# A change to a kernel

A Trainium2 kernel in raw Bass. Each change is traced through the code before it is run; then its result is given, and at the end why.

## The inputs

From the reference program:

~~~python
kernel_name = 'mk_decoder_preln_d1_seqx_r4_8d13db'
~~~

The reference program's inputs, by name, type and shape:

~~~text
x: float32 [1, 2048, 256]
ctx_1024: float32 [1, 1601, 256]
mask_BxS2_ik0: int32 [1, 1601]
L0_attn_Wq: float32 [256, 256]
L0_attn_Wk: float32 [256, 256]
L0_attn_Wv: float32 [256, 256]
L0_xattn_Wq: float32 [256, 256]
L0_xattn_bq: float32 [256]
L0_xattn_Wk: float32 [256, 256]
L0_xattn_bk: float32 [256]
L0_xattn_Wv: float32 [256, 256]
L0_xattn_bv: float32 [256]
L0_ffn_w1: float32 [1024, 256]
L0_ffn_conv_w: float32 [1024, 1, 3]
L0_ffn_conv_b: float32 [1024]
L0_ffn_w2: float32 [256, 1024]
~~~

## The kernel

This version passes the check below. Parts that the changes do not touch are left out, as marked.

~~~python
from contextlib import ExitStack
import numpy as np
import concourse.bass as bass
from concourse import mybir
P = 128
T = 2048
D = 256
TILES = T // P
CH = D // P
S2 = 1601
KT = (S2 + P - 1) // P
LAST = S2 - (KT - 1) * P
H = 16
W = D // H
F = 1024
FT = F // P
BANK = 512
QB = T // BANK
HG = 4
GROUPS = H // HG
# ... lines 21 to 28 left out
C_ROW = MASK_ROW + 2
ROWS = C_ROW + 2
HALF_ROWS = 64
PAIRS = H // 2
EXPONENT = 0x7F800000
GAIN = 256.0
# ... lines 35 to 39 left out
FP16 = mybir.dt.float16
# ... lines 41 to 43 left out
AX = mybir.AxisListType
def keys_in(kt):
    return LAST if kt == KT - 1 else P
class Steps:
    def __init__(self, engine, sem):
        self.engine, self.sem, self.n = engine, sem, 0
# ... lines 50 to 55 left out
    def then(self, instruction):
        self.need(self.mark(instruction))
class Map:
    def __init__(self, nc, start, end):
        self.nc, self.at, self.end = nc, start, end
    def copy_from_here(self, end=None):
        return Map(self.nc, self.at, self.end if end is None else end)
    def place(self, name, shape, dt=F32):
        size = 2 if dt in (FP16, BF16) else 4
        for n in shape[1:]:
            size *= n
        offset = self.at
        self.at = offset + (size + 31) // 32 * 32
        assert self.at <= self.end, (name, self.at, self.end)
        return self.nc.alloc_sbuf_tensor_at(name, shape, dt, offset=offset)
# ... lines 71 to 74 left out
        self.values = area.place("values_sb", [P, KT, H, 2 * W])
        self.q_at = area.at
# ... lines 77 to 98 left out
def build(nc, x, ctx_in, mask, wa, wx, bx, w1, w2, cw, cb, cos, sin, out):
    with ExitStack() as whole:
        def sem(name):
            return whole.enter_context(nc.semaphore(name))
        top = nc.sbuf_usable_end // 32 * 32
        area = Map(nc, (nc.sbuf_base + 31) // 32 * 32, top)
# ... lines 105 to 108 left out
        ident_b = area.place("ident_b", [P, P], BF16)
        ident_h = area.place("ident_h", [P, P], FP16)
        ones_f = area.place("ones_f", [P, P])
# ... lines 112 to 124 left out
        v_steps = Steps(nc.vector, sem("dve_own"))
# ... lines 126 to 129 left out
        cross = CrossState(nc, cross_area, sem)
        quantiser = Levels(nc, x_sb, stats, meanvar, rstd, std, wmean, parts, level_rows, sem, v_steps)
        attend(nc, cross, cross_area.copy_from_here(), x_sb, ident, ident_b, ident_h, ones_f, stats, meanvar, std, rstd, preload, sem, v_steps, p_steps,
               x, ctx_in, mask, wa, wx, bx, cw, cb, cos, sin, cw_sb, cb_sb)
        cross_attention(nc, cross, cross_area.copy_from_here(top - KEPT), x_sb, quantiser, preload, stats, ident, ident_h, ones_f, sem, v_steps,
                        w1, w2, w1q, w2q, wmean, wmean_inv)
        feed_forward(nc, area.copy_from_here(top - KEPT), x_sb, out, ident, ident_h, w1q, w2q, cw_sb, cb_sb, quantiser, preload, sem, v_steps)
QT = BANK // P
ROUNDS = QB * GROUPS
STEPS = KT
WIDE = S2 // BANK
CHUNKS = WIDE + 1
# ... lines 142 to 147 stand in the diff
def width(i):
    return min((i + 1) * P + 1, T)
def score_groups():
    groups, through = [], []
    for i in range(TILES):
        tiles = (width(i) + P - 1) // P
# ... lines 154 to 156 left out
GROUP, THROUGH = score_groups()
NG = len(GROUP)
def first_group(i):
    return THROUGH[i - 1] if i else 0
class Plan:
    def __init__(self):
# ... lines 163 to 165 left out
        self.place, self.before, self.given = {}, {}, {}
        last = {}
        turn = 0
        for g in range(-2, NG + 1):
# ... lines 170 to 173 left out
            if g == first_group(15):
                for bank in range(4):
                    last[bank] = ("scores", 0)
            for i, bank in ((2, 1), (6, 2), (10, 3)):
# ... lines 178 to 184 stand in the diff
                    self.before[kind, n, part] = last.get(bank)
                    last[bank] = (kind, n)
    def add(self, g, text):
        for word in text.split():
            name = word.rstrip("0123456789")
# ... lines 190 to 215 stand in the diff
        add(first_group(13) + 1, "q4 q5")
        add(first_group(13) + 3, "feats1")
        units = [("max", (0, j)) for j in range(NMAX)]
        for g in range(14, NG):
            opening = g == first_group(GROUP[g][0])
            for where in ((self.end,) if opening else (self.mid, self.end)):
                for n in range(2 if g < first_group(10) else 1):
                    if units:
                        where[g].append(units.pop(0))
                        if not units:
                            where[g].append(("fm", 0))
        assert not units
        self.mid[first_group(15) + 2].append(("rows", 0))
        lead = [("max", (1, j)) for j in range(LEAD)]
        self.end[NG] += [("qn", 3)] + lead[0:6] + [("qm", 3)] + lead[6:12]
# ... lines 231 to 237 stand in the diff
def attend(nc, cross, area, x_sb, ident, ident_b, ident_h, ones_f, stats, meanvar, std, rstd, preload, sem, v_steps, p_steps,
           x, ctx_in, mask, wa, wx, bx, cw, cb, cos, sin, cw_sb, cb_sb):
    with ExitStack() as st:
        key_feats, values_sb, q_all = cross.key_feats, cross.values, cross.q_all
        q_tok, q_feats, splits = cross.q_tok, cross.q_feats, cross.splits
        part_max, neg_max, shift, max_tok, max_rows = cross.part_max, cross.neg_max, cross.shift, cross.max_tok, cross.max_rows
# ... lines 244 to 257 stand in the diff
        normedT2 = area.place("normedT2", [P, CH, BANK])
# ... lines 259 to 267 stand in the diff
        q_wide = over(normed_at, "q_wide", [P, HG, BANK], FP16)
        causal = area.place("causal", [P, P + 1], BF16)
        var_eps = area.place("var_eps", [P, TILES])
# ... lines 271 to 276 stand in the diff
        mask_parts = area.place("mask_parts", [P, KT, 2], FP16)
        bq_scaled = area.place("bq_scaled", [P, D])
# ... lines 279 to 290 left out
        banks = [st.enter_context(nc.psum_tensor("s_ps", [P, T])), st.enter_context(nc.psum_tensor("aux_ps", [P, BANK]))]
        s_ps, aux_ps = banks
        tp = [st.enter_context(nc.psum_tensor(f"tp2_{i}", [P, BANK])) for i in range(2)]
        o_ps = st.enter_context(nc.psum_tensor("o2_ps", [P, BANK]))
        def aux(kind, n, part=0):
            b = PLAN.place[kind, n, part]
            return aux_ps[:] if b == 4 else s_ps[:, b * BANK:(b + 1) * BANK]
        x_loaded = [sem(f"x_loaded{c}") for c in range(QB)]
        table_loaded = [sem(f"table_loaded{c}") for c in range(QB)]
        wa_loaded = sem("wa_loaded")
# ... lines 301 to 303 left out
        conv_loaded = sem("conv_loaded")
        consts = sem("consts")
# ... lines 306 to 312 stand in the diff
        diag_ready, peak_full, peak_read = sem("diag_ready"), sem("peak_full"), sem("peak_read")
        ratio_ready, root_ready, k_scaled = sem("ratio_ready"), sem("root_ready"), sem("k_scaled")
        high_ready, low_ready, mask_done = sem("high_ready"), sem("low_ready"), sem("mask_done")
        kf_full, kf_copied = sem("kf_full"), sem("kf_copied")
        tail_clear, tok_clear = sem("tail_clear"), sem("tok_clear")
        var2, std2, normed2_ready = sem("var2_ready"), sem("std2_ready"), sem("normed2_ready")
        qt_full, qt_copied = sem("qt_full"), sem("qt_copied")
        q_full, q_ready = sem("q_full"), sem("q_ready")
# ... lines 321 to 331 stand in the diff
                return qk_read, 4 * (RANK[n] + 1)
            if kind == "kv":
                return kv_read, 2 * (n + 1)
            if kind == "q":
                return q_ready, 2 * (n + 1)
            if kind == "max":
# ... lines 338 to 350 stand in the diff
            rows_of_x(0)
            tables(0)
            sp.dma_start(wx_sb[:], wx).then_inc(wx_loaded, 16)
            sp.dma_start(ctx_sb[:, 0:KT - 1, :], ctx_in[0:(KT - 1) * P, :].rearrange("(t p) d -> p t d", p=P)).then_inc(ctx_loaded, 16)
            sp.dma_start(ctx_sb[0:LAST, KT - 1, :], ctx_in[(KT - 1) * P:S2, :]).then_inc(ctx_loaded, 16)
# ... lines 356 to 368 stand in the diff
            for b in range(2):
                for j in range(2):
                    row = b * HALF_ROWS + C_ROW + j
                    src = (b * 2 + j) * (HG // 2)
                    sp.dma_start(q_feats[0][row:row + 1, :, :], max_rows[src:src + HG // 2, :]).then_inc(cross.max_placed, 16)
        @block.scalar
        def _(act):
            act.dma_start(wa_sb[:], wa).then_inc(wa_loaded, 16)
            def tasks(todo):
                for kind, n in todo:
                    if kind == "ln":
# ... lines 380 to 385 stand in the diff
                        if tb:
                            act.wait_ge(v_full, 2 * tb)
                        nc.scalar.activation(normedT[:, c, :], aux("turn", n), ACT.Copy).then_inc(turn_copied, 1)
                    elif kind == "wq":
                        act.wait_ge(wsum_read, 1)
# ... lines 391 to 397 stand in the diff
                        act.wait_ge(ctx_full, n + 1)
                        nc.scalar.activation(ctxT[:, n % CH, cols], aux("ctx", n)[:, 0:cols.stop - cols.start], ACT.Copy).then_inc(ctx_copied, 1)
                    elif kind == "un":
                        act.wait_ge(ratio_ready, 1)
                        nc.scalar.activation(root[:], ratio[:], ACT.Sqrt).then_inc(root_ready, 1)
                    elif kind == "kh":
# ... lines 404 to 408 left out
                        for m in (0, 2):
                            nc.scalar.activation(key_tok[b][0:k, :, m * W:(m + 1) * W], k_f[0:k, n, :].rearrange("p (h w) -> p h w", h=H),
                                                 ACT.Copy).then_inc(high_ready, 1)
# ... lines 412 to 415 left out
                    elif kind == "qt":
                        tb, c = divmod(n, CH)
# ... lines 418 to 421 left out
                    elif kind == "feats":
                        act.wait_ge(cross.feats_full, n + 1)
                        both = aux("feats", n).bitcast(FP16).rearrange("p (a n) -> p a n", a=HG // 2)
                        if n == 0:
                            act.wait_ge(wide_clear, 1)
                            for half in range(2):
                                rows = slice(half * HALF_ROWS, half * HALF_ROWS + C_ROW)
                                nc.scalar.activation(q_wide[:].rearrange("p (a b) n -> p b a n", b=2)[rows, half], both[rows], ACT.Copy).then_inc(wide_ready, 1)
                        nc.scalar.activation(q_feats[n][:], both, ACT.Copy).then_inc(cross.feats_read, 1)
                    elif kind == "rows":
                        act.wait_ge(cross.rows_full, 1)
                        nc.scalar.activation(max_rows[:], aux("rows", 0).bitcast(FP16)[0:2 * HG, 0:BANK], ACT.Copy).then_inc(cross.rows_read, 1)
                        act.wait_ge(cross.rows_read, 1)
                        act.sem_inc(cross.max_rows_ready, 1)
            def exps(i):
                act.wait_ge(bias_ready, i + 1)
                if i < 4:
                    act.wait_ge(probs_clear, i + 1)
# ... lines 440 to 452 stand in the diff
            exps(0)
            tasks(PLAN.end[-1])
            for g, (i, tiles) in enumerate(GROUP):
                copy_group(g)
                if g == min(first_group(i) + 1, THROUGH[i] - 1) and i + 1 < TILES:
# ... lines 458 to 463 left out
        def _(pool):
            nc.gpsimd.memset(ident[:], 0.0).then_inc(consts, 1)
            nc.gpsimd.memset(ident_b[:], 0.0).then_inc(consts, 1)
            nc.gpsimd.memset(ident_h[:], 0.0).then_inc(consts, 1)
            nc.gpsimd.memset(causal[:], 0.0).then_inc(consts, 1)
            nc.gpsimd.memset(ones_f[:], 1.0).then_inc(consts, 1)
# ... lines 470 to 473 left out
            nc.gpsimd.affine_select(out=causal[:], in_=causal[:], compare_op=ALU.is_ge, fill=MASKED, base=1,
                                    pattern=[[-1, P + 1]], channel_multiplier=1).then_inc(consts, 1)
            nc.gpsimd.memset(k_f[:, KT - 1, :], 0.0).then_inc(tail_clear, 1)
            near = 3 * P
            for cols in (slice(0, near), slice(near, T)):
# ... lines 479 to 486 stand in the diff
            def tasks(todo):
                for kind, n in todo:
                    if kind == "qk":
                        rotate(n)
                    elif kind == "kh":
                        k, b = keys_in(n), n % NFK
                        pool.wait_ge(high_ready, 2 * (n + 1))
                        nc.gpsimd.tensor_tensor(key_tok[b][0:k, :, W:2 * W], k_f[0:k, n, :].rearrange("p (h w) -> p h w", h=H),
                                                key_tok[b][0:k, :, 0:W], ALU.subtract).then_inc(low_ready, 1)
                    elif kind == "qz":
                        pool.wait_ge(turn_full, CH * QB)
# ... lines 498 to 521 left out
        def _(dve):
            def floor_power(value):
                bits = value.bitcast(I32)
                v_steps.then(nc.vector.tensor_scalar(bits, bits, EXPONENT, None, ALU.bitwise_and))
# ... lines 526 to 528 left out
            def moments(c):
                dve.wait_ge(x_loaded[c], 16)
                part = slice(c * PER, (c + 1) * PER)
                tiles = range(c * PER, (c + 1) * PER)
# ... lines 533 to 539 left out
            def normalise(c, to, done):
                part = slice(c * PER, (c + 1) * PER)
                v_steps.then(nc.vector.reciprocal(rstd[:, part], std[:, part]))
                for t in range(PER):
                    tt = c * PER + t
# ... lines 545 to 559 stand in the diff
                k = keys_in(kt)
                if kt == 0:
                    dve.wait_ge(wx_loaded, 32)
# ... lines 563 to 565 left out
                nc.vector.tensor_tensor(k_f[0:k, kt, :], both[0:k, 0:D], bx_sb[0:k, 1, :], ALU.add).then_inc(kv_read, 1)
                nc.vector.tensor_tensor(values_sb[0:k, kt, :, 0:W], both[0:k, D:2 * D].rearrange("p (h w) -> p h w", h=H),
                                        bx_sb[0:k, 2, :].rearrange("p (h w) -> p h w", h=H), ALU.add).then_inc(kv_read, 1)
            def squares():
                dve.wait_ge(wx_loaded, 32)
                nc.vector.tensor_tensor(wq_square[:], wx_sb[:, :, 0, :], wx_sb[:, :, 0, :], ALU.mult).then_inc(square_ready, 1)
# ... lines 572 to 580 left out
            def units():
# ... lines 582 to 585 left out
                dve.wait_ge(peak_read, 1)
                v_steps.then(nc.vector.tensor_scalar(k_peak[:], k_peak[:], LEAST, None, ALU.max))
                largest_unit(1, k_peak[:])
                nc.vector.tensor_scalar(ratio[:], limit[:, 0:1], k_peak[:, 0:1], GAIN / TOP, ALU.mult, ALU.mult).then_inc(ratio_ready, 1)
                dve.wait_ge(root_ready, 1)
                v_steps.then(nc.vector.tensor_tensor(unit[:, 0:1], root[:], limit[:, 0:1], ALU.min))
                floor_power(unit[:, 0:1])
                v_steps.then(nc.vector.reciprocal(unit[:, 1:2], unit[:, 0:1]))
                v_steps.then(nc.vector.tensor_scalar(unit[:, 1:2], unit[:, 1:2], GAIN, limit[:, 1:2], ALU.mult, ALU.min))
                floor_power(unit[:, 1:2])
# ... lines 596 to 604 stand in the diff
                        if n:
                            dve.wait_ge(turn_full, CH * n)
                        normalise(n, normed, normed1)
                    elif kind == "wp":
                        squares()
                    elif kind == "wq":
                        dve.wait_ge(wsum_full, 1)
                        nc.vector.tensor_reduce(wq_sum[:], aux("wq", 0)[:, 0:D], AX.X, ALU.max).then_inc(wsum_read, 1)
# ... lines 613 to 620 left out
                        nc.vector.tensor_reduce(k_peak[:], aux("pk", 0)[:, 0:P], AX.X, ALU.max).then_inc(peak_read, 1)
# ... lines 622 to 648 left out
                    elif kind == "max":
# ... lines 650 to 652 left out
                        if c < WIDE:
                            nc.vector.tensor_reduce(part_max[r][:, t, h, c:c + 1], aux("max", n), AX.X, ALU.max).then_inc(cross.max_read, 1)
                        else:
                            nc.vector.tensor_reduce(part_max[r][:, :, h, c], aux("max", n)[:, 0:QT * TAIL].rearrange("p (t n) -> p t n", t=QT),
                                                    AX.X, ALU.max).then_inc(cross.max_read, 1)
                    elif kind == "fm":
                        dve.wait_ge(cross.max_read, NMAX)
                        nc.vector.tensor_reduce(neg_max[:], part_max[0][:].rearrange("p t h c -> p (t h) c"), AX.X, ALU.max,
                                                negate=True).then_inc(cross.neg_ready, 1)
# ... lines 662 to 671 stand in the diff
                dve.wait_ge(x1_done, i + 1)
                v_steps.then(nc.vector.bn_stats(stats[:, i, :], x_sb[:, i, :]))
                v_steps.then(nc.vector.bn_aggr(meanvar[:, i, :], stats[:, i, :]))
            tasks(PLAN.end[-2])
            row_max(0)
            tasks(PLAN.end[-1])
            for g, (i, tiles) in enumerate(GROUP):
# ... lines 679 to 686 stand in the diff
            tasks(PLAN.end[NG])
        @block.tensor
        def _(pe):
            def bank(kind, n, part=0):
                last_use = PLAN.before[kind, n, part]
                if last_use:
                    pe.wait_ge(*freed(last_use))
                return aux(kind, n, part)
            def tasks(todo):
                for kind, n in todo:
                    if kind == "turn":
                        tb, c = divmod(n, CH)
                        pe.wait_ge(normed1, PER * (tb + 1))
                        to = bank("turn", n)
# ... lines 701 to 706 stand in the diff
                        for c in range(CH):
                            last = nc.tensor.matmul(to[:, 0:D], ones_f[:], wq_square[:, c, :], start=c == 0, stop=c == CH - 1)
                        last.then_inc(wsum_full, 1)
                    elif kind == "qk":
                        pe.wait_ge(turn_copied, CH * (n // 2 + 1))
                        pe.wait_ge(wa_loaded, 16)
                        for half in range(2):
                            to = bank("qk", n, half)
# ... lines 715 to 717 left out
                    elif kind == "v":
                        pe.wait_ge(turn_copied, CH * (n // 2 + 1))
                        to = bank("v", n)
                        for t in range(2):
                            cols = slice((2 * (n % 2) + t) * P, (2 * (n % 2) + t + 1) * P)
# ... lines 723 to 725 left out
                    elif kind == "ctx":
                        a, b = CTX_GROUPS[n // CH]
                        pe.wait_ge(ctx_loaded, 32)
                        to = bank("ctx", n)
# ... lines 730 to 733 left out
                    elif kind == "kv":
# ... lines 735 to 737 left out
                        to = bank("kv", n)
# ... lines 739 to 744 left out
                        nc.tensor.matmul(bank("pk", 0)[:, 0:P], ones_f[:], k_diag[:], start=True, stop=True).then_inc(peak_full, 1)
                    elif kind == "kf":
# ... lines 747 to 749 left out
                        to = bank("kf", n).bitcast(FP16)
# ... lines 751 to 753 left out
                    elif kind == "qt":
                        tb, c = divmod(n, CH)
                        pe.wait_ge(normed2_ready, PER * (tb + 1))
                        to = bank("qt", n)
# ... lines 758 to 760 left out
                    elif kind == "q":
                        pe.wait_ge(qt_copied, CH * (n // 2 + 1))
                        to = bank("q", n)
                        for t in range(2):
                            cols = slice((2 * (n % 2) + t) * P, (2 * (n % 2) + t + 1) * P)
# ... lines 766 to 768 left out
                    elif kind == "feats":
                        pe.wait_ge(splits.tok_ready, 2 * (n + 1))
                        to = bank("feats", n).bitcast(FP16)
# ... lines 772 to 778 left out
                    elif kind == "max":
# ... lines 780 to 786 left out
                        to, pair = bank("max", n), (r % GROUPS * HG + h) // 2
# ... lines 788 to 795 left out
                    elif kind == "rows":
                        pe.wait_ge(cross.max_tok_ready, 1)
                        to = bank("rows", 0).bitcast(FP16)
# ... lines 799 to 801 left out
            def scores(i):
                if i:
                    pe.wait_ge(probs_ready, i)
                if PLAN.given.get(i):
# ... lines 806 to 825 stand in the diff
            def values(g, half):
# ... lines 827 to 841 stand in the diff
            tasks(PLAN.end[-2])
            scores(0)
            tasks(PLAN.end[-1])
            for g, (i, tiles) in enumerate(GROUP):
                if g == first_group(i):
                    pe.wait_ge(probs_ready, i + 1)
# ... lines 848 to 861 stand in the diff
FEATS_STEP = STEPS - 7
FINISH_STEP = STEPS - 5
MAX_STEP = STEPS - 3
SB = 3
# ... lines 866 to 890 left out
class Ring:
    def __init__(self):
        self.place, self.reads = {}, []
        count = {"max": NMAX + LEAD, "feats": 2, "rows": 1, "out": 0, "wsum": 0}
        def use(kind, r, j=0):
# ... lines 896 to 907 left out
    def bank(self, kind, r, j=0):
        return self.place[kind, r, j] % MB
    def before(self, kind, r, j=0):
        p = self.place[kind, r, j]
        return self.reads[p - MB] if p >= MB else None
class Levels:
    def __init__(self, nc, x_sb, stats, meanvar, rstd, std, wmean, parts, rows, sem, v_steps):
        self.nc, self.x_sb, self.stats, self.meanvar, self.rstd, self.std = nc, x_sb, stats, meanvar, rstd, std
        self.wmean, self.parts, self.rows, self.v_steps = wmean, parts, rows, v_steps
# ... lines 917 to 930 left out
        part = slice(tiles.start, tiles.stop)
        nc.vector.tensor_scalar(self.std[:, part], self.meanvar[:, part, 1], EPS, None, ALU.add).then_inc(self.var_ready, 1)
    def roots(self, act, tiles, count):
        part = slice(tiles.start, tiles.stop)
        act.wait_ge(self.var_ready, count)
        self.nc.scalar.activation(self.std[:, part], self.std[:, part], ACT.Sqrt).then_inc(self.std_ready, 1)
    def scales(self, part, n, ready):
        nc, then = self.nc, self.v_steps.then
# ... lines 939 to 945 left out
        nc, v_steps = self.nc, self.v_steps
        part = slice(block * QT, (block + 1) * QT)
# ... lines 948 to 960 left out
    def finish(self, pool, block, normed):
        nc, step = self.nc, self.rows["step"]
        tiles = slice(block * QT, (block + 1) * QT)
# ... lines 964 to 968 left out
        high, low = self.parts
# ... lines 970 to 974 left out
class QuerySplits:
# ... lines 976 to 980 left out
    def split(self, pool, t0, g, count):
        nc = self.nc
        src = self.q_all[:, t0:t0 + QT, g * HG * W:(g + 1) * HG * W].rearrange("p t (h w) -> p t h w", h=HG)
# ... lines 984 to 991 left out
def cross_attention(nc, cross, area, x_sb, quantiser, preload, stats, ident, ident_h, ones_f, sem, v_steps, w1, w2, w1q, w2q, wmean, wmean_inv):
    with ExitStack() as st:
        def ps(stack, name, shape, dt=F32):
            return stack.enter_context(nc.psum_tensor(name, shape, dt))
# ... lines 996 to 1000 left out
        total_inv = area.place("xtotal_inv", [P, QT, HG])
# ... lines 1002 to 1006 left out
        s_ps = [ps(st, f"xs_ps{i}", [P, BANK]) for i in range(SB)]
        m_ps = [ps(st, f"m_ps{i}", [P, BANK]) for i in range(MB)]
        o_ps = ps(st, "xo_ps", [P, BANK])
# ... lines 1010 to 1024 left out
        wsum_read = sem("wsum2_read")
# ... lines 1026 to 1039 left out
        def _(pool):
# ... lines 1041 to 1050 left out
            def residual(r):
                qb, g = divmod(r, GROUPS)
                view = out_sb[:].rearrange("p (t h w) -> p t h w", t=QT, h=HG)
                pool.wait_ge(total_ready, r + 1)
                pool.wait_ge(out_read, r + 1)
                nc.gpsimd.tensor_tensor(normal[:], view[:, :, :, 0:W], total_inv[:].rearrange("p t (h a) -> p t h a", a=1).to_broadcast([P, QT, HG, W]),
                                        ALU.mult).then_inc(normal_ready, 1)
                pool.wait_ge(normal_ready, r + 1)
                heads = x_sb[:, qb * QT:(qb + 1) * QT, g * HG * W:(g + 1) * HG * W]
                nc.gpsimd.tensor_tensor(heads, heads, normal[:].rearrange("p t h w -> p t (h w)"), ALU.add).then_inc(x2_ready, 1)
            def quantise_weights(piece):
                n, c = divmod(piece, 4)
                src = w_f[n][:, c * BANK:(c + 1) * BANK]
# ... lines 1064 to 1085 left out
        def _(sp):
            sp.dma_start(w_f[0][:].rearrange("p (c f) -> p c f", c=CH), w1).then_inc(w_loaded, 16)
            sp.dma_start(w_f[1][:].rearrange("p (c f) -> p c f", c=FT), w2).then_inc(w_loaded, 16)
            for r in range(1, ROUNDS):
                sp.wait_ge(max_rows_ready, r + 1)
                for b in range(2):
                    for j in range(2):
                        row = b * HALF_ROWS + C_ROW + j
                        src = (b * 2 + j) * (HG // 2)
# ... lines 1095 to 1256 left out
            def values(r, k, part):
                n, keys, g = r * STEPS + k, keys_in(k), r % GROUPS
                cols = slice(part * BANK // 2, (part + 1) * BANK // 2)
                pe.wait_ge(exps_done, (n + 1) * HG)
                if k == 0 and r:
                    pe.wait_ge(out_copied, r)
                for h in range(HG):
                    last = nc.tensor.matmul(o_ps[h * 32:(h + 1) * 32, cols], values_sb[0:keys, k, g * HG + h, :], probs[n % 2][0:keys, h, cols],
                                            start=k == 0 and part == 0, stop=k == STEPS - 1 and part == 1, tile_position=(0, h * 32), skip_group_check=True)
                if part:
                    last.then_inc(values_done, 1)
# ... lines 1268 to 1302 left out
def feed_forward(nc, area, x_sb, out, ident, ident_h, w1q, w2q, cw_sb, cb_sb, quantiser, preload, sem, v_steps):
    with ExitStack() as st:
        def ps(stack, name, shape, dt=F32):
            return stack.enter_context(nc.psum_tensor(name, shape, dt))
# ... lines 1307 to 1514 left out
            def residual(n):
                dve.wait_ge(y_full, n + 1)
                for t in range(2):
                    tile = 2 * n + t
                    nc.vector.scalar_tensor_tensor(x_sb[:, tile, :], y_ps[n % 2][:, t * D:(t + 1) * D], dequant[:, tile:tile + 1],
                                                   x_sb[:, tile, :], ALU.mult, ALU.add).then_inc(y_read, 1)
# ... lines 1521 to 1563 left out
    bias = np.stack([a["L0_xattn_bq"], a["L0_xattn_bk"], a["L0_xattn_bv"]])
# ... lines 1565 to 1589 left out
~~~

## The check

Each version is built for the chip and then run in the instruction-level simulator with its race detector on. The run must end, and the outputs must be finite and agree with the reference within bounds. A version can fail by a data race, a semaphore race, a deadlock, NaN or inf, wrong values, a read of memory that it has not written, or a refusal by the build. The simulator fills memory that was never written with NaN and refuses most reads of bytes that still belong to an earlier tile. The race detector takes semaphore waits and drains, with what follows from them, as order. Queue order serves between TensorE's matmuls and transposes, except in the row-tile case below; on another engine it does not order a compute instruction's write after an earlier compute instruction's read, whatever the distance. It also counts as data races, when nothing orders them, two engines on one PSUM bank and 32-partition quadrant, reads included; two matmuls from different row tiles of one tiling mode into one bank and quadrant; and two Pool instructions in which different Q7 cores both read or both write the same 16 partitions, the cores being counted from each operand's start partition. A wait on an engine's compute instruction covers its earlier compute instructions. Most reads of SBUF or PSUM bytes last written under another tensor's name are refused, padding included.

## Change 1, to the kernel above

~~~diff
--- before.py
+++ after.py
@@ -142,6 +142,9 @@
 TAIL = S2 - WIDE * BANK
 NMAX = HG * (QT * WIDE + 1)
 LEAD = 16
+PART_TOP = 32768.0
+PART_LEAST = 1e-12
+PROB_LOG = 14.0 * 0.6931471805599453
 PER = TILES // QB
 CTX_GROUPS = [(a, min(a + 4, KT)) for a in range(0, KT, 4)]
 QK_ORDER = [1, 0, 3, 2, 5, 4, 7, 6]
@@ -178,7 +181,7 @@
                 if g == first_group(i):
                     self.given[i + 1] = last.get(bank)
             for kind, n in self.mid[g] + self.end[g]:
-                for part in range({"qk": 2}.get(kind, kind in PSUM_KINDS)):
+                for part in range({"qk": 2, "wn": 2}.get(kind, kind in PSUM_KINDS)):
                     bank = banks[turn % len(banks)]
                     turn += 1
                     self.place[kind, n, part] = bank
@@ -190,26 +193,26 @@
             self.end[g].append((name, int(word[len(name):])))
     def write(self):
         add = self.add
-        add(-2, "ln0 nm0 turn0 turn1 qk1 qk0 v0 v1 ln1 ctx0 ctx1 kv0 kv1 ln2 ln3")
+        add(-2, "wn0 ln0 nm0 wu0 turn0 turn1 qk1 qk0 v0 ql1 v1 ql0 ln1 ctx0 ctx1 kv0 kv1 ln2 ln3")
         add(-1, "nm1 kv2 kv3 turn2 turn3 ctx2 ctx3")
-        add(0, "qk3 qk2 kv4 kv5")
+        add(0, "qk3 qk2 kv4 ql3 kv5 ql2")
         add(1, "v2 v3 kv6 kv7 ctx4 ctx5")
         add(2, "wp0 nm2 kv8 kv9 ctx6 ctx7 kv10 kv11")
         add(3, "kv12 kp0 turn4 turn5 wq0")
         add(4, "qk5 pk0")
-        add(5, "qk4 qn0 un0")
-        add(6, "v4 v5 kh0 kh1 kh2 kh3 qm0")
-        add(7, "kf0 kf1 kh4 kh5 qt0 qt1")
-        add(8, "kf2 kf3 kh6 kh7 q0 q1 nm3")
-        add(9, "kf4 kf5 kh8 kh9 qs0 turn6 turn7")
-        add(10, "kf6 kf7 kh10 kh11 qk7")
-        add(11, "kf8 kf9 kh12 qk6")
-        add(12, "kf10 kf11 v6 v7 qz0")
+        add(5, "qk4 ql5")
+        add(6, "v4 qn0 un0 v5 ql4 kh0 kh1")
+        add(7, "kh2 kh3 qm0 kf0 kf1")
+        add(8, "kh4 kh5 kf2 kf3 qt0 qt1 nm3")
+        add(9, "kh6 kh7 kf4 kf5 q0 q1 turn6 turn7")
+        add(10, "kh8 kh9 kf6 kf7 qs0 qk7")
+        add(11, "kh10 kh11 kf8 kf9 qk6 ql7")
+        add(12, "kh12 kf10 kf11 v6 v7 ql6 qz0")
         add(13, "kf12 feats0 qs1")
-        add(15, "qn1")
-        add(16, "qm1")
-        add(17, "qt2 qt3")
-        add(18, "q2 q3")
+        add(16, "qn1")
+        add(17, "qm1")
+        add(18, "qt2 qt3")
+        add(19, "q2 q3")
         add(first_group(12) + 1, "qn2")
         add(first_group(12) + 2, "qm2")
         add(first_group(12) + 3, "qt4 qt5")
@@ -231,7 +234,7 @@
         add(NG, "qt6 qt7")
         self.end[NG] += lead[12:]
         add(NG, "q6 q7")
-PSUM_KINDS = ("turn", "qk", "wq", "v", "ctx", "kv", "pk", "kf", "qt", "q", "feats", "max", "rows")
+PSUM_KINDS = ("turn", "wn", "qk", "wq", "v", "ctx", "kv", "pk", "kf", "qt", "q", "feats", "max", "rows")
 PLAN = Plan()
 def max_number(unit):
     return unit[0] * NMAX + unit[1]
@@ -244,14 +247,21 @@
         def over(other, name, shape, dt=F32, skip=0):
             return nc.alloc_sbuf_tensor_at(name, shape, dt, offset=other + skip)
         start = area.at
-        qT = [area.place(f"qT{i}", [P, CH, BANK]) for i in range(2)]
-        kT = area.place("kT", [P, CH, T])
-        v_sb = area.place("v_sb", [P, TILES, D])
+        q_parts = [[area.place(f"qT_{part}{i}", [P, CH, BANK], FP16) for part in ("high", "low")] for i in range(2)]
+        k_parts = [area.place(f"kT_{part}", [P, CH, T], FP16) for part in ("high", "low")]
+        wa_square = over(area.at, "wa_square", [P, CH, 3, D])
+        v_parts = [area.place(f"v_{part}", [P, TILES, D], FP16) for part in ("high", "low")]
+        turned = [area.place("turned0", [P, CH, BANK])]
+        wa_norm = area.place("wa_norm", [P, 3])
+        part_unit = area.place("part_unit", [P, 3])
+        part_back = area.place("part_back", [P, 3])
+        exp_scale = area.place("exp_scale", [P, 1])
         probs = [area.place(f"probs2_{i}", [P, T]) for i in range(2)]
-        probsT = area.place("probsT", [P, 4, BANK])
+        probsT = [area.place(f"probsT_{part}", [P, 4, BANK], FP16) for part in ("high", "low")]
         normed_at = area.at
         normed = area.place("normed1", [P, PER, D])
         normedT = area.place("normedT1", [P, CH, BANK])
+        turned.append(over(area.at, "turned1", [P, CH, BANK]))
         wq_square = over(area.at, "wq_square", [P, CH, D])
         k_diag = over(area.at, "k_diag", [P, P], skip=CH * D * 4)
         normed2 = area.place("normed2", [P, PER, D])
@@ -259,9 +269,9 @@
         wa_sb = area.place("wa_sb", [P, CH, 3, D])
         wx_sb = area.place("wx_sb", [P, CH, 3, D])
         bx_sb = area.place("bx_sb", [P, 3, D])
-        cos_sb = [area.place(f"cos_sb{i}", [P, BANK]) for i in range(2)]
-        sin_sb = [area.place(f"sin_sb{i}", [P, BANK]) for i in range(2)]
-        odd_sin = area.place("odd_sin", [P, BANK])
+        cos_sb = area.place("cos_sb", [P, BANK])
+        sin_sb = area.place("sin_sb", [P, BANK])
+        odd_sin = over(cross.q_at, "odd_sin", [P, BANK], skip=KT * D * 4)
         odd_cos = area.place("odd_cos", [P, BANK])
         NFK = 4
         key_tok = [over(cross.q_feats_at, f"key_tok{i}", [P, H, HALF_ROWS], FP16, skip=i * H * HALF_ROWS * 2) for i in range(NFK)]
@@ -271,6 +281,7 @@
         neg_row = area.place("neg_row", [P, TILES])
         bias = area.place("bias", [P, TILES])
         total = area.place("total", [P, TILES])
+        total_back = area.place("total_back", [P, TILES])
         total_inv = area.place("total_inv", [P, TILES])
         mask_i = area.place("mask_i", [P, KT], I32)
         mask_f = area.place("mask_f", [P, KT])
@@ -306,7 +317,10 @@
         var1, std1, normed1 = sem("var1_ready"), sem("std1_ready"), sem("normed1_ready")
         turn_full, turn_copied = sem("turn_full"), sem("turn_copied")
         qk_full, qk_read, qk_rotated = sem("qk_full"), sem("qk_read"), sem("qk_rotated")
-        v_full, v_copied = sem("v_full"), sem("v_copied")
+        v_full, v_high, v_low = sem("v_full"), sem("v_high"), sem("v_low")
+        qk_high, qk_low = sem("qk_high"), sem("qk_low")
+        squares_ready, norms_full, norms_read = sem("wa_squares"), sem("wa_norms_full"), sem("wa_norms_read")
+        norm_root_ready, units_ready = sem("wa_norm_root"), sem("part_units")
         ctx_full, ctx_copied = sem("ctx_full"), sem("ctx_copied")
         kv_full, kv_read = sem("kv_full"), sem("kv_read")
         square_ready, wsum_full, wsum_read, norm_ready = sem("square_ready"), sem("wsum_full"), sem("wsum_read"), sem("q_norm_ready")
@@ -321,11 +335,15 @@
         wide_clear, wide_ready = sem("wide_clear"), sem("wide_ready")
         probs_clear = sem("probs_clear")
         s_full, bias_ready, probs_ready = sem("s_full"), sem("bias_ready"), sem("probs_ready")
-        tp_full, tp_copied = sem("tp2_full"), sem("tp2_copied")
+        tp_full, tp_high, tp_low = sem("tp2_full"), sem("tp2_high"), sem("tp2_low")
         pv_done, x1_done = sem("pv_done"), sem("x1_done")
         block = st.enter_context(nc.Block())
-        SCALE = float(D) ** -0.5
         RANK = {n: k for k, n in enumerate(QK_ORDER)}
+        def turned_at(n):
+            return turned[RANK[n] % 2 if RANK[n] < 4 else 0]
+        def parts_of(n):
+            tb, j = divmod(n, 2)
+            return [part[:, :, tb * BANK:(tb + 1) * BANK] for part in k_parts] if j else [part[:] for part in q_parts[tb % 2]]
         def freed(use):
             kind, n = use
             if kind == "qk":
@@ -338,13 +356,13 @@
                 return cross.max_read, max_number(n) + 1
             if kind == "scores":
                 return probs_ready, TILES
-            return {"turn": turn_copied, "v": v_copied, "ctx": ctx_copied, "wq": wsum_read, "pk": peak_read, "kf": kf_copied,
+            return {"turn": turn_copied, "v": v_low, "wn": norms_read, "ctx": ctx_copied, "wq": wsum_read, "pk": peak_read, "kf": kf_copied,
                     "qt": qt_copied, "feats": cross.feats_read, "rows": cross.rows_read}[kind], n + 1
         @block.sync
         def _(sp):
             def tables(c):
                 for table, src in ((cos_sb, cos), (sin_sb, sin)):
-                    sp.dma_start(table[c % 2][:], src[:, c * BANK:(c + 1) * BANK]).then_inc(table_loaded[c], 16)
+                    sp.dma_start(table[:], src[:, c * BANK:(c + 1) * BANK]).then_inc(table_loaded[c], 16)
             def rows_of_x(c):
                 sp.dma_start(x_sb[:, c * PER:(c + 1) * PER, :],
                              x[c * BANK:(c + 1) * BANK, :].rearrange("(t p) d -> p t d", p=P)).then_inc(x_loaded[c], 16)
@@ -356,13 +374,12 @@
             sp.dma_start(bx_sb[:], bx).then_inc(wx_loaded, 16)
             sp.dma_start(mask_i[:], mask).then_inc(mask_loaded, 16)
             rows_of_x(1)
-            tables(1)
             rows_of_x(2)
             rows_of_x(3)
             sp.dma_start(cw_sb[:], cw).then_inc(conv_loaded, 16)
             sp.dma_start(cb_sb[:], cb).then_inc(conv_loaded, 16)
-            for c in range(2, QB):
-                sp.wait_ge(qk_read, 4 * 2 * (c - 1))
+            for c in range(1, QB):
+                sp.wait_ge(qk_read, 4 * 2 * c)
                 tables(c)
             sp.wait_ge(conv_loaded, 32)
             sp.wait_ge(cross.max_rows_ready, 1)
@@ -380,6 +397,16 @@
                         part = slice(n * PER, (n + 1) * PER)
                         act.wait_ge(var1, n + 1)
                         nc.scalar.activation(std[:, part], var_eps[:, part], ACT.Sqrt).then_inc(std1, 1)
+                    elif kind == "wu":
+                        act.wait_ge(norms_read, 1)
+                        nc.scalar.activation(wa_norm[:], wa_norm[:], ACT.Sqrt, scale=2.0 * D).then_inc(norm_root_ready, 1)
+                    elif kind == "ql":
+                        k = RANK[n]
+                        act.wait_ge(units_ready, 1)
+                        act.wait_ge(qk_rotated, 2 * (k + 1))
+                        if n % 2 == 0 and n >= 4:
+                            act.wait_ge(s_full, PER * (n // 2 - 1))
+                        nc.scalar.activation(parts_of(n)[0], turned_at(n)[:], ACT.Copy, scale=part_unit[:, n % 2:n % 2 + 1]).then_inc(qk_high, 1)
                     elif kind == "turn":
                         tb, c = divmod(n, CH)
                         act.wait_ge(turn_full, n + 1)
@@ -391,7 +418,9 @@
                         nc.scalar.activation(q_norm[:], wq_sum[:], ACT.Sqrt, scale=float(D)).then_inc(norm_ready, 1)
                     elif kind == "v":
                         act.wait_ge(v_full, n + 1)
-                        nc.scalar.activation(v_sb[:, 2 * n:2 * n + 2, :], aux("v", n).rearrange("p (t d) -> p t d", t=2), ACT.Copy).then_inc(v_copied, 1)
+                        act.wait_ge(units_ready, 1)
+                        nc.scalar.activation(v_parts[0][:, 2 * n:2 * n + 2, :], aux("v", n).rearrange("p (t d) -> p t d", t=2), ACT.Copy,
+                                             scale=part_unit[:, 2:3]).then_inc(v_high, 1)
                     elif kind == "ctx":
                         a, b = CTX_GROUPS[n // CH]
                         cols = slice(a * P, min(b * P, S2))
@@ -440,13 +469,13 @@
                 if i >= 2:
                     act.wait_ge(tp_full, THROUGH[i - 2])
                 nc.scalar.activation(probs[i % 2][:, 0:width(i)], s_ps[:, 0:width(i)], ACT.Exp, bias=bias[:, i:i + 1],
-                                     scale=SCALE, accum_out=total[:, i:i + 1]).then_inc(probs_ready, 1)
+                                     scale=exp_scale[:, 0:1], accum_out=total[:, i:i + 1]).then_inc(probs_ready, 1)
             def copy_group(g):
                 act.wait_ge(tp_full, g + 1)
                 if g >= 4:
                     act.wait_ge(pv_done, g - 3)
                 n = len(GROUP[g][1]) * P
-                nc.scalar.activation(probsT[:, g % 4, 0:n], tp[g % 2][:, 0:n], ACT.Copy).then_inc(tp_copied, 1)
+                nc.scalar.activation(probsT[0][:, g % 4, 0:n], tp[g % 2][:, 0:n], ACT.Copy).then_inc(tp_high, 1)
             act.wait_ge(consts, 9)
             preload(ACT.Sqrt)
             tasks(PLAN.end[-2])
@@ -479,8 +508,7 @@
                 for i in range(2):
                     nc.gpsimd.memset(probs[i][:, cols], 0.0).then_inc(probs_clear, 1)
             def rotate(n):
-                tb, j = divmod(n, 2)
-                dst = kT[:, :, tb * BANK:(tb + 1) * BANK] if j else qT[tb % 2][:]
+                dst = turned_at(n)
                 pool.wait_ge(qk_read, 4 * (RANK[n] + 1))
                 nc.gpsimd.tensor_tensor(dst[:, 0, :], dst[:, 0, :], odd_sin[:], ALU.subtract).then_inc(qk_rotated, 1)
                 nc.gpsimd.tensor_tensor(dst[:, 1, :], dst[:, 1, :], odd_cos[:], ALU.add).then_inc(qk_rotated, 1)
@@ -545,15 +573,15 @@
                     nc.vector.tensor_scalar(to[:, t, :], x_sb[:, tt, :], meanvar[:, tt, 0:1], rstd[:, tt:tt + 1],
                                             ALU.subtract, ALU.mult).then_inc(done, 1)
             def rotations(n):
-                tb, j = divmod(n, 2)
-                dst = kT[:, :, tb * BANK:(tb + 1) * BANK] if j else qT[tb % 2][:]
+                tb = n // 2
+                dst = turned_at(n)
                 if RANK[n]:
                     dve.wait_ge(qk_rotated, 2 * RANK[n])
-                if j == 0 and tb >= 2:
-                    dve.wait_ge(s_full, PER * (tb - 1))
+                if RANK[n] >= 2:
+                    dve.wait_ge(qk_low, CH * (RANK[n] - 1 if RANK[n] <= 4 else RANK[n]))
                 dve.wait_ge(table_loaded[tb], 32)
                 dve.wait_ge(qk_full, RANK[n] + 1)
-                even, odd, cos_t, sin_t = aux("qk", n, 0), aux("qk", n, 1), cos_sb[tb % 2], sin_sb[tb % 2]
+                even, odd, cos_t, sin_t = aux("qk", n, 0), aux("qk", n, 1), cos_sb, sin_sb
                 for o, i, tab in ((dst[:, 0, :], even, cos_t), (odd_sin[:], odd, sin_t), (dst[:, 1, :], even, sin_t), (odd_cos[:], odd, cos_t)):
                     nc.vector.tensor_tensor(o, i, tab[:], ALU.mult).then_inc(qk_read, 1)
             def keys_values(kt):
@@ -596,9 +624,44 @@
                 nc.vector.tensor_scalar(k_f[:].rearrange("p t d -> p (t d)"), k_f[:].rearrange("p t d -> p (t d)"), unit[:, 1:2], None, ALU.mult).then_inc(k_scaled, 1)
                 v_steps.then(nc.vector.tensor_scalar(q_unit[:], unit[:, 0:1], W ** -0.5, None, ALU.mult))
                 v_steps.then(nc.vector.tensor_scalar(bq_scaled[:], bx_sb[:, 0, :], q_unit[:, 0:1], None, ALU.mult))
+            def part_units():
+                dve.wait_ge(norms_full, 1)
+                nc.vector.tensor_reduce(wa_norm[:, 0:2], aux("wn", 0, 0).rearrange("p (j d) -> p j d", j=2), AX.X, ALU.max)
+                nc.vector.tensor_reduce(wa_norm[:, 2:3], aux("wn", 0, 1)[:, 0:D], AX.X, ALU.max).then_inc(norms_read, 1)
+                dve.wait_ge(norm_root_ready, 1)
+                v_steps.then(nc.vector.tensor_scalar(wa_norm[:], wa_norm[:], PART_LEAST, None, ALU.max))
+                v_steps.then(nc.vector.reciprocal(part_unit[:], wa_norm[:]))
+                v_steps.then(nc.vector.tensor_scalar(part_unit[:], part_unit[:], PART_TOP, None, ALU.mult))
+                floor_power(part_unit[:])
+                v_steps.then(nc.vector.reciprocal(part_back[:], part_unit[:]))
+                nc.vector.tensor_scalar(exp_scale[:], part_back[:, 0:1], part_back[:, 1:2], float(D) ** -0.5, ALU.mult, ALU.mult).then_inc(units_ready, 1)
+            def low_qk(n):
+                high, low = parts_of(n)
+                dve.wait_ge(units_ready, 1)
+                dve.wait_ge(qk_high, RANK[n] + 1)
+                for c in range(CH):
+                    nc.vector.scalar_tensor_tensor(low[:, c, :], turned_at(n)[:, c, :], part_unit[:, n % 2:n % 2 + 1], high[:, c, :],
+                                                   ALU.mult, ALU.subtract).then_inc(qk_low, 1)
+            def low_v(n):
+                high, low = [part[:, 2 * n:2 * n + 2, :].rearrange("p t d -> p (t d)") for part in v_parts]
+                dve.wait_ge(v_high, n + 1)
+                nc.vector.scalar_tensor_tensor(low, aux("v", n), part_unit[:, 2:3], high, ALU.mult, ALU.subtract).then_inc(v_low, 1)
+            def low_probs(g):
+                dve.wait_ge(tp_high, g + 1)
+                n = len(GROUP[g][1]) * P
+                nc.vector.tensor_tensor(probsT[1][:, g % 4, 0:n], tp[g % 2][:, 0:n], probsT[0][:, g % 4, 0:n], ALU.subtract).then_inc(tp_low, 1)
             def tasks(todo):
                 for kind, n in todo:
-                    if kind == "ln":
+                    if kind == "wn":
+                        dve.wait_ge(wa_loaded, 16)
+                        nc.vector.tensor_tensor(wa_square[:], wa_sb[:], wa_sb[:], ALU.mult).then_inc(squares_ready, 1)
+                    elif kind == "wu":
+                        part_units()
+                    elif kind == "ql":
+                        low_qk(n)
+                    elif kind == "v":
+                        low_v(n)
+                    elif kind == "ln":
                         moments(n)
                     elif kind == "nm":
                         dve.wait_ge(std1, n + 1)
@@ -662,10 +725,11 @@
             def row_max(i):
                 dve.wait_ge(s_full, i + 1)
                 v_steps.then(nc.vector.tensor_reduce(neg_row[:, i:i + 1], s_ps[:, 0:width(i)], AX.X, ALU.max, negate=True))
-                nc.vector.tensor_scalar(bias[:, i:i + 1], neg_row[:, i:i + 1], SCALE, None, ALU.mult).then_inc(bias_ready, 1)
+                nc.vector.tensor_scalar(bias[:, i:i + 1], neg_row[:, i:i + 1], exp_scale[:, 0:1], PROB_LOG, ALU.mult, ALU.add).then_inc(bias_ready, 1)
             def residual(i):
                 dve.wait_ge(probs_ready, i + 1)
-                v_steps.then(nc.vector.reciprocal(total_inv[:, i:i + 1], total[:, i:i + 1]))
+                v_steps.then(nc.vector.reciprocal(total_back[:, i:i + 1], total[:, i:i + 1]))
+                v_steps.then(nc.vector.tensor_scalar(total_inv[:, i:i + 1], total_back[:, i:i + 1], part_back[:, 2:3], None, ALU.mult))
                 dve.wait_ge(pv_done, THROUGH[i])
                 nc.vector.scalar_tensor_tensor(x_sb[:, i, :], o_ps[:, 0:D], total_inv[:, i:i + 1], x_sb[:, i, :],
                                                ALU.mult, ALU.add).then_inc(x1_done, 1)
@@ -679,8 +743,10 @@
                 if g == first_group(i):
                     if i + 1 < TILES:
                         row_max(i + 1)
-                    if i:
-                        residual(i - 1)
+                before = GROUP[g - 1][0] if g else 0
+                if before and g - 1 == first_group(before):
+                    residual(before - 1)
+                low_probs(g)
                 tasks(PLAN.mid[g])
                 tasks(PLAN.end[g])
             residual(TILES - 1)
@@ -701,6 +767,15 @@
                         for t in range(PER):
                             last = nc.tensor.transpose(to[:, t * P:(t + 1) * P], normed[:, t, c * P:(c + 1) * P], ident[:])
                         last.then_inc(turn_full, 1)
+                    elif kind == "wn":
+                        pe.wait_ge(squares_ready, 1)
+                        to = bank("wn", 0, 0)
+                        for c in range(CH):
+                            nc.tensor.matmul(to, ones_f[:], wa_square[:, c, 0:2, :].rearrange("p j d -> p (j d)"), start=c == 0, stop=c == CH - 1)
+                        to = bank("wn", 0, 1)
+                        for c in range(CH):
+                            last = nc.tensor.matmul(to[:, 0:D], ones_f[:], wa_square[:, c, 2, :], start=c == 0, stop=c == CH - 1)
+                        last.then_inc(norms_full, 1)
                     elif kind == "wq":
                         pe.wait_ge(square_ready, 1)
                         to = bank("wq", 0)
@@ -806,20 +881,23 @@
                     pe.wait_ge(*freed(PLAN.given[i]))
                 wide = width(i)
                 tb, kb = i // PER, (wide - 1) // BANK
-                pe.wait_ge(qk_rotated, 2 * (max(RANK[2 * tb], RANK[2 * kb + 1]) + 1))
-                q = qT[tb % 2][:, :, i % PER * P:(i % PER + 1) * P]
+                pe.wait_ge(qk_low, CH * (max(RANK[2 * tb], RANK[2 * kb + 1]) + 1))
+                q_high, q_low = [part[:, :, i % PER * P:(i % PER + 1) * P] for part in q_parts[tb % 2]]
+                k_high, k_low = k_parts
                 for b in range((wide + BANK - 1) // BANK):
                     cols = slice(b * BANK, min((b + 1) * BANK, wide))
                     lo, hi = max(cols.start, i * P), cols.stop
-                    nc.tensor.matmul(s_ps[:, cols], q[:, 0, :], kT[:, 0, cols], start=True, stop=False)
-                    if hi > lo:
-                        nc.tensor.matmul(s_ps[:, lo:hi], ident_b[:], causal[:, lo - i * P:hi - i * P], start=False, stop=False)
-                    last = nc.tensor.matmul(s_ps[:, cols], q[:, 1, :], kT[:, 1, cols], start=False, stop=True)
+                    for c in range(CH):
+                        nc.tensor.matmul(s_ps[:, cols], q_high[:, c, :], k_high[:, c, cols], start=c == 0, stop=False)
+                        if c == 0 and hi > lo:
+                            nc.tensor.matmul(s_ps[:, lo:hi], ident_b[:], causal[:, lo - i * P:hi - i * P], start=False, stop=False)
+                        nc.tensor.matmul(s_ps[:, cols], q_high[:, c, :], k_low[:, c, cols], start=False, stop=False)
+                        last = nc.tensor.matmul(s_ps[:, cols], q_low[:, c, :], k_high[:, c, cols], start=False, stop=c == CH - 1)
                 last.then_inc(s_full, 1)
             def transposes(g):
                 i, tiles = GROUP[g]
                 if g >= 2:
-                    pe.wait_ge(tp_copied, g - 1)
+                    pe.wait_ge(tp_low, g - 1)
                 for n, j in enumerate(tiles):
                     last = nc.tensor.transpose(tp[g % 2][:, n * P:(n + 1) * P], probs[i % 2][:, j * P:(j + 1) * P], ident[:])
                 last.then_inc(tp_full, 1)
@@ -827,15 +905,16 @@
                 i, tiles = GROUP[g]
                 mine = tiles[:2] if half == 0 else tiles[2:]
                 if half == 0:
-                    pe.wait_ge(tp_copied, g + 1)
-                    pe.wait_ge(v_copied, tiles[-1] // 2 + 1)
+                    pe.wait_ge(tp_low, g + 1)
+                    pe.wait_ge(v_low, tiles[-1] // 2 + 1)
                     if tiles[0] == 0 and i:
                         pe.wait_ge(x1_done, i)
                 for j in mine:
                     n = j - tiles[0]
                     k = min(P, width(i) - j * P)
-                    last = nc.tensor.matmul(o_ps[:, 0:D], probsT[0:k, g % 4, n * P:(n + 1) * P], v_sb[0:k, j, :],
-                                            start=j == 0, stop=g == THROUGH[i] - 1 and j == tiles[-1])
+                    for p, v in ((0, 0), (0, 1), (1, 0)):
+                        last = nc.tensor.matmul(o_ps[:, 0:D], probsT[p][0:k, g % 4, n * P:(n + 1) * P], v_parts[v][0:k, j, :],
+                                                start=j == 0 and (p, v) == (0, 0), stop=g == THROUGH[i] - 1 and j == tiles[-1] and p == 1)
                     if j == tiles[-1]:
                         last.then_inc(pv_done, 1)
             pe.wait_ge(consts, 9)
@@ -848,14 +927,15 @@
                     if i + 1 < TILES:
                         scores(i + 1)
                 transposes(g)
-                if g:
-                    values(g - 1, 0)
+                if g >= 2:
+                    values(g - 2, 0)
                 tasks(PLAN.mid[g])
-                if g:
-                    values(g - 1, 1)
+                if g >= 2:
+                    values(g - 2, 1)
                 tasks(PLAN.end[g])
-            values(NG - 1, 0)
-            values(NG - 1, 1)
+            for g in range(NG - 2, NG):
+                values(g, 0)
+                values(g, 1)
             tasks(PLAN.end[NG])
 OUT_STEP = 2
 WSUM_STEP = 4
~~~

### Trace

1. Inventory, in diff order.
 - Constants PART_TOP, PART_LEAST, PROB_LOG.
 - Plan: "wn" takes two PSUM turns; new words `wn0`, `wu0` and `ql0..ql7`; some key and query tasks shift by a group.
 - PSUM_KINDS gains "wn".
 - SBUF: fp16 pairs `q_parts`, `k_parts`, `v_parts`, `probsT`; fp32 `turned` (two buffers); `wa_square` over `v_parts`; single `cos_sb`/`sin_sb`; `odd_sin` over the q area; small unit tiles; `total_back`.
 - Semaphores: `v_high`, `v_low`, `qk_high`, `qk_low`, `wa_squares`, norm and unit semaphores, `tp_high`, `tp_low`.
 - `turned_at`, `parts_of`, `freed` for v and wn; SP table reload waits.
 - ACT: `wu`, `ql`, v high part, exp scale, probsT high part.
 - Pool rotates in `turned`.
 - DVE: `rotations` waits, `part_units`, `low_qk`, `low_v`, `low_probs`, row_max bias, later residual.
 - PE: wn matmuls, three-product scores and values, values two groups late.

2. Space. qT was 2 × 4096 B and is now 4 × 2048 B; kT is 16384 B against 2 × 8192 B; v is 16384 B against 2 × 8192 B; probsT is 8192 B against 2 × 4096 B. `turned0` adds 4096 B. Removing one cos, one sin and the placed odd_sin gives back 6144 B. The small tiles add 32 × 4 + 64 = 192 B. The net is a fall of 1856 B, so no space failure comes from this.

3. Overlays. `wa_square` is 2·3·256·4 = 6144 B, inside v_high's 8192 B. Can ACT write v_high while PE still reads the squares? ACT's v task has `act.wait_ge(units_ready, 1)`; `part_units` waits `norms_full`, attached to the last wn matmul. The write is ordered. `odd_sin` starts 13·1024 = 13312 B past q_at and ends at 15360 B. The size of q_all is in lines left out. Its tile dimension gives 16 KiB if it is fp32 [P, TILES, D], in which case the overlay meets only tiles 13 and 14, which q6/q7 write at the end.

4. Opening sequence. DVE runs wn0 (squares, needs wa_loaded), ln0, nm0, wu0. ACT runs ln0, then wu0, which waits `norms_read`; DVE sends that before it waits `norm_root_ready`. PE runs both wn matmul groups on `squares_ready`. No cycle. The two reduces into `wa_norm` write disjoint columns and the later one's increment covers the earlier. The ALU forms (`scalar_tensor_tensor` with one PSUM tensor input, fp16 output in SBUF) are legal for VectorE.

5. Early rotations. QK_ORDER = [1,0,3,2,5,4,7,6], so RANK is 1→0, 0→1, 3→2, 2→3, 5→4, 4→5, 7→6, 6→7. `turned_at` takes `RANK[n] % 2 if RANK[n] < 4 else 0`: ranks 0, 2, 4, 5, 6, 7 use turned0 and ranks 1, 3 use turned1. At -2 the order is "qk1 qk0 v0 ql1 v1 ql0". Ranks 0 and 1 need no qk_low. ACT's v0 sends v_high before ql1, and DVE's `low_v(0)` comes before `low_qk(1)`, so both queues agree. After ql1 and ql0, qk_low = 4.

6. Group 0: "qk3 qk2 kv4 ql3 kv5 ql2". Rank 2 waits CH·(2−1) = 2, rank 3 waits CH·(3−1) = 4. Both are already met. After ql3 and ql2, qk_low = 8. Does squares() then overwrite turned1 unordered after low_qk(2)'s read, since wq_square shares its address? The DVE passes v_steps waits in row_max between group 0 and group 2, and a wait on an own instruction covers the earlier ones. This closes.

7. Groups 4 and 5: `add(4, "qk5 pk0")` and `add(5, "qk4 ql5")`. qk5 has rank 4 and waits CH·(4−1) = 6, which 8 meets. qk4 has rank 5. The line is `dve.wait_ge(qk_low, CH * (RANK[n] - 1 if RANK[n] <= 4 else RANK[n]))`, giving 2·5 = 10. Who raises qk_low from 8 to 10? Its only printed incrementer is `low_qk`, CH = 2 times per call, and the next call is `low_qk(5)` for ql5. That call belongs to the DVE too, and ql5 stands after qk4 in the same list.

8. Could the lists be reordered, or the rotation run from elsewhere? `add` appends words in text order to `self.end[g]`, and DVE's `tasks` walks `for kind, n in todo`. The branch that calls `rotations` for qk lies in the left-out lines, but `rotations` is DVE code and kind "qk" is its task; Pool's `rotate(n)` waits the qk_read increments it makes. Taken so, DVE stops at qk_low ≥ 10 while holding the only instructions that could supply it. ACT's ql5 only raises qk_high and cannot help. The Trainium skill's page on VectorE's place in the hierarchy (Trainium Architecture) describes one instruction stream per engine with waits through semaphores, so later DVE work does not pass the blocked wait.

9. The same pattern repeats: "qk7" at group 10, then "qk6 ql7" at group 11. Rank 7 waits 14 while ql5, ql4 and the earlier calls give 12, and ql7 would be next. The wait itself guards a real hazard: turned0 still holds rank 4's data when rank 5 is to be written. Its count matches the single buffer, while the task order fits two buffers.

10. Attention pipeline, briefly. PE runs values(g−2) at group g, DVE's low_probs(g) needs ACT's tp_high g+1, and transposes(g) waits tp_low g−1, raised by low_probs(g−2). Residual(i−1) runs one group after first_group(i) and needs pv_done = THROUGH[i−1], whose last group is g−2, issued by PE at g. x1_done for tile i is needed by PE one group later than the DVE gives it. No cycle there. Scaling by PROB_LOG puts peak probabilities at 2^14, inside fp16, and part_back in total_inv removes v's scale.

11. Weighing. The overlays and early counts hold. Nothing seen before group 5 yields a race or a refusal. The rank-5 rotation waits for an increment that the same queue issues later, on every schedule: PE then lacks q for tile 8 onward, and the later key work on DVE never comes. The forecast is that the kernel stops in deadlock at DVE's group 5 tasks.

Verdict before the run: it deadlocks (chance of passing: 4 in 100).

### Result

The version deadlocked.

~~~text
DeadlockException: Deadlock detected!
simulate(): machine quiescent with 35 timeline(s) still parked — deadlock:
  core 0 I-170: parked on SemWait { wait: SyncWait { sync_type: semaphore, id: 145, ant_name: Some("qk_read"), wait_mode: sem_ge_imm, wait_value: Some(24), wait_reg: None }, receive_overhead_ns: 0 }
  core 0 I-1972: parked on SemWait { wait: SyncWait { sync_type: semaphore, id: 145, ant_name: Some("qk_read"), wait_mode: sem_ge_imm, wait_value: Some(24), wait_reg: None }, receive_overhead_ns: 29 }
  core 0 I-295: parked on SemWait { wait: SyncWait { sync_type: semaphore, id: 178, ant_name: Some("var2_ready"), wait_mode: sem_ge_imm, wait_value: Some(1), wait_reg: None }, receive_overhead_ns: 8 }
  core 0 I-617: parked on SemWait { wait: SyncWait { sync_type: semaphore, id: 145, ant_name: Some("qk_read"), wait_mode: sem_ge_imm, wait_value: Some(24), wait_reg: None }, receive_overhead_ns: 35 }
[cut]
~~~

## Trying a fix

Steps 7 and 9 found it. The cut message parks waiters on `qk_read` at 24, rank 5's four reads after rank 4's 20; `var2_ready` lies behind. `low_qk(5)` must precede qk4, and `low_qk(7)` must precede qk6: swap both pairs, keeping `turned0` guarded.

~~~diff
--- before.py
+++ after.py
@@ -201,5 +201,5 @@
         add(3, "kv12 kp0 turn4 turn5 wq0")
         add(4, "qk5 pk0")
-        add(5, "qk4 ql5")
+        add(5, "ql5 qk4")
         add(6, "v4 qn0 un0 v5 ql4 kh0 kh1")
         add(7, "kh2 kh3 qm0 kf0 kf1")
@@ -207,5 +207,5 @@
         add(9, "kh6 kh7 kf4 kf5 q0 q1 turn6 turn7")
         add(10, "kh8 kh9 kf6 kf7 qs0 qk7")
-        add(11, "kh10 kh11 kf8 kf9 qk6 ql7")
+        add(11, "kh10 kh11 kf8 kf9 ql7 qk6")
         add(12, "kh12 kf10 kf11 v6 v7 ql6 qz0")
         add(13, "kf12 feats0 qs1")
~~~

`ql5` raises `qk_low` to 10 before rank 5 waits for 10; `ql4` gives 12 for rank 6, and `ql7` gives 14 before rank 7. `ql` takes no PSUM turn, so bank placement stays. Counts for `scores` remain reachable. The risk is a second fault after group 5, perhaps in the `odd_sin` overlay or left-out task branches, but the printed order shows none. Chance of passing: 86 in 100.

The patched version passed the check.

The pass confirms the patched order for ranks 5 and 7 together; neither hunk was tested alone, and the patched version was not run on a chip. The patch cures the fault: both waits stay, and the low parts they count are now issued first. It gives up no overlap that one `turned0` allowed and no part of the change. The try's placing of `var2_ready` behind the stall rests on left-out lines. No other rank needs mending.

## Why change 1 failed

The rule comes from the code's counts: the increments that a wait still lacks must come from other queues or from instructions that stand ahead of the wait in its own queue, and must not depend on instructions that stand behind the wait in its own queue. The Trainium skill (TensorE page) calls VectorE's queue strict FIFO, so a chip would hang too; not run.

Before the change the rotations wrote straight into `kT` and the two `qT` buffers. The refill of `qT` waited on `s_full`, which PE raises, so no rotation waited for an increment from its own queue.

The trace in hindsight. The forecast was right, and step 7 decided it. Step 9's second instance, 12 against 14, also recounts correctly; the failing run stopped before it, and the patched version has it reordered. Step 8 rested on the left-out branch that calls `rotations`; the stop at `qk_read` 24 supports it. Step 3 guessed the shape of `q_all` for the `odd_sin` overlay; the deadlock left that open, while the pass of the patched version, which keeps the overlay, settles for the simulator that it does no harm.

To carry over. When several destination buffers are folded into one staging buffer guarded by a new wait, count the increments already made at each wait and check that the missing ones neither stand later in the same engine's task list nor depend, through another engine, on work that does, especially where the buffer count drops from two to one.
